# A change to a kernel

A Trainium2 kernel in raw Bass. Each change is traced through the code before it is run; then its result is given, and at the end why.

## The inputs

From the reference program:

~~~python
kernel_name = 'mk_seq_preln_d1_jaxref_r2_fc97ed'
_drawn_inputs = setup_inputs
def setup_inputs(seed: int=0):
    np.random.seed(seed)
    _w = jnp.asarray
    def _L0_attn_setup():
        import jax, jax.numpy as jnp
        import numpy as np
        EPS = 1e-08
        def unit_projection(x):
            f = jnp.fft.fft(x)
            f = f / (jnp.abs(f) + EPS)
            return jnp.fft.ifft(f).real
        def bind(a, b):
            return jnp.fft.ifft(jnp.fft.fft(a) * jnp.fft.fft(b)).real
        def unbind(s, a):
            return jnp.fft.ifft(jnp.fft.fft(s) * jnp.conj(jnp.fft.fft(a))).real
        key = jax.random.key(seed)
        B, S, D = (4, 2048, 512)
        ks = jax.random.split(key, 7)
        scale = 1.0 / np.sqrt(D)
        x = jax.random.normal(ks[0], (B, S, D), dtype=jnp.float32)
        Wq = jax.random.uniform(ks[1], (D, D), jnp.float32, -scale, scale)
        bq = jax.random.uniform(ks[2], (D,), jnp.float32, -scale, scale)
        Wk = jax.random.uniform(ks[3], (D, D), jnp.float32, -scale, scale)
        bk = jax.random.uniform(ks[4], (D,), jnp.float32, -scale, scale)
        Wv = jax.random.uniform(ks[5], (D, D), jnp.float32, -scale, scale)
        bv = jax.random.uniform(ks[6], (D,), jnp.float32, -scale, scale)
        return {'x': x, 'Wq': Wq, 'bq': bq, 'Wk': Wk, 'bk': bk, 'Wv': Wv, 'bv': bv}
    _L0_attn_in = _L0_attn_setup()
    def _L0_ffn_setup():
        import jax, jax.numpy as jnp
        import numpy as np
        DIM = 512
        DEPTH = 7
        PAR = 8
        N_NODES = 2 ** (DEPTH + 1) - 1
        WIDTH = PAR * N_NODES
        key = jax.random.key(seed)
        k1, k2, k3, k4 = jax.random.split(key, 4)
        init_k = float(np.sqrt(1.0 / DIM))
        init_k2 = float(np.sqrt(1.0 / ((DEPTH + 1) * PAR)))
        oldx = jax.random.normal(k1, (4, 1024, DIM), dtype=jnp.float32)
        W_in = jax.random.uniform(k2, (WIDTH, DIM), jnp.float32, -init_k, init_k)
        b_in = jax.random.uniform(k3, (WIDTH,), jnp.float32, -init_k, init_k)
        W_out = jax.random.uniform(k4, (DIM, WIDTH), jnp.float32, -init_k2, init_k2)
        return {'oldx': oldx, 'W_in': W_in, 'b_in': b_in, 'W_out': W_out}
    _L0_ffn_in = _L0_ffn_setup()
    _d = {'L0_attn_x': _L0_attn_in['x'], 'L0_attn_Wq': _L0_attn_in['Wq'], 'L0_attn_bq': _L0_attn_in['bq'], 'L0_attn_Wk': _L0_attn_in['Wk'], 'L0_attn_bk': _L0_attn_in['bk'], 'L0_attn_Wv': _L0_attn_in['Wv'], 'L0_attn_bv': _L0_attn_in['bv'], 'L0_ffn_W_in': _L0_ffn_in['W_in'], 'L0_ffn_b_in': _L0_ffn_in['b_in'], 'L0_ffn_W_out': _L0_ffn_in['W_out']}
    _x0 = _d['L0_attn_x']
    _d['L0_attn_x'] = jax.random.normal(jax.random.fold_in(jax.random.key(seed), 1), (2, 4096, 512), dtype=_x0.dtype)
    del _x0
    return _d
def setup_inputs(seed=0):
    import zlib
    import numpy as np
    out = dict(_drawn_inputs(seed))
    spreads = {}
    factors = {'L0_ffn_b_in': 5.354}
    for name, (base, spread) in spreads.items():
        noise = np.random.default_rng([zlib.crc32(name.encode()), seed]).standard_normal(out[name].shape)
        drawn = base * np.exp(spread * noise) if base else spread * noise
        out[name] = jnp.asarray(drawn.astype(out[name].dtype))
    for name, factor in factors.items():
        out[name] = (out[name] * factor).astype(out[name].dtype)
    return out
~~~

## The kernel

This version passes the check below. Parts that the changes do not touch are left out, as marked.

~~~python
from contextlib import ExitStack
import concourse.bass as bass
from concourse import mybir
P = 128
D = 512
KT = D // P
SEQ = 4096
TOK = 8192
T = 256
J = T // P
NB = TOK // T
SEQ_BLOCKS = SEQ // T
TREES = 8
NODES = 255
INNER = 127
GATHERED = (0, 1, 2)
LEAVES = len(GATHERED)
ROUNDS = ((0, 1, 2),)
ROUND_OF = {g: rnd for rnd, part in enumerate(ROUNDS) for g in part}
COLUMN = {}
for _t in range(TREES):
    for _c in range(1 if _t in GATHERED else 2):
        COLUMN[_t, _c] = len(COLUMN)
DENSE = len(COLUMN)
WIDTH = DENSE * P
ROW, ROW_BIAS, ROW_OUT = 1028, 512, 516
HB = D // 2
QI = D // 4 - 1
INSIDE = [*range(1, QI + 1, 2), *range(2, QI + 1, 2)]
ODDS = (QI + 1) // 2
MIRRORED = ([m for m in INSIDE] + [HB - m for m in INSIDE] + [D - m for m in INSIDE] + [HB + m for m in INSIDE]
            + [0, D // 4, HB, 3 * D // 4])
HALVES = ([D // 4, *range(1, QI + 1)], [0, *(HB - m for m in range(1, QI + 1))],
          [3 * D // 4, *(D - m for m in range(1, QI + 1))], [HB, *(HB + m for m in range(1, QI + 1))])
FOLD_ROWS = [e for part in HALVES for e in part]
EVEN_COLS = HB + 1
COS_EVEN, COS_ODD = slice(0, QI + 2), slice(QI + 2, 2 * QI + 3)
SIN_ODD, SIN_EVEN = slice(2 * QI + 3, 3 * QI + 4), slice(3 * QI + 4, D)
ALU = mybir.AluOpType
ACT = mybir.ActivationFunctionType
F32 = mybir.dt.float32
F16 = mybir.dt.float16
BF16 = mybir.dt.bfloat16
U32 = mybir.dt.uint32
I32 = mybir.dt.int32
AX_X = mybir.AxisListType.X
RMAX = bass.bass_isa.ReduceOp.max
X_SCALE = 2.0 ** 11
LN_EPS = 1e-5
UNIT_EPS = 1e-8
ROOT_DOWN = 2.0 ** -28
ONE_EXP = 1 << 23
LEAST_EXP = 89
TOP = 14
A_DOWN = 2.0 ** -10
OFF_PATH = 2.0 ** 71
HELD = 4
TABLE_SCALE = 2.0 ** 14
IDFT_SCALE = 2.0 / D / TABLE_SCALE
K, V, Q, G_IN, G_OUT = range(5)
GROUPS = 5
PIECES = 4
FOLD_RING = 5
WARM = 30
ARENA = 26392
def build(nc, x, wk, wv, wq, b_kvq, w_in_t, b_in_t, w_out_t, dft, eye, table_hi, table_lo, running_d,
          path_d, flags, keep_d, leaf_rows, leaf_ids, out):
    with ExitStack() as ctx:
        def sb(name, shape, dt=F32):
            return ctx.enter_context(nc.sbuf_tensor(name, shape, dt))
        def sem(name):
            return ctx.enter_context(nc.semaphore(name))
        wf_hi = sb("wf_hi", [P, 3, KT, D], F16)
        wf_lo = sb("wf_lo", [P, 3, KT, D], F16)
        win_mem = sb("win_mem", [P, KT * WIDTH])
        wout_mem = sb("wout_mem", [P, DENSE * D])
        half = KT * WIDTH // 2
        win_hi = win_mem[:, 0:half].bitcast(F16).rearrange("p (k w) -> p k w", k=KT)
        win_lo = win_mem[:, half:].bitcast(F16).rearrange("p (k w) -> p k w", k=KT)
        wout_hi = wout_mem[:, 0:half].bitcast(F16).rearrange("p (m d) -> p m d", d=D)
        wout_lo = wout_mem[:, half:].bitcast(F16).rearrange("p (m d) -> p m d", d=D)
        tab_hi = sb("tab_hi", [P, D], F16)
        tab_lo = sb("tab_lo", [P, D], F16)
        running = sb("running", [P, 2 * P + 3])
        upper, full, row_of = running[:, 0:P], running[:, P:2 * P], running[0:96, 2 * P:2 * P + 3]
        path = sb("path", [P, 2 * P], F16)
        flag = sb("flag", [P, 2])
        keep = sb("keep", [P, NB + 1])
        bias_f = sb("bias_f", [P, KT, 3])
        bias_im0 = sb("bias_im0", [P, 3])
        bias_in = sb("bias_in", [P, 2, TREES])
        thr = sb("thr", [P, TREES])
        eps_s = sb("eps_s", [P, 3])
        eps_sp = sb("eps_sp", [P, J, 3])
        ln_eps = sb("ln_eps", [P, 1])
        root_warm = sb("root_warm", [P, 1])
        s_logit = sb("s_logit", [P, 1])
        s_act = sb("s_act", [P, 1])
        s_out = sb("s_out", [P, 1])
        off = sb("off", [P, 1])
        off_inv = sb("off_inv", [P, 1])
        one = sb("one", [P, 1])
        leaf_id = sb("leaf_id", [P, LEAVES], F16)
        on_leaf = sb("on_leaf", [P, LEAVES, T], F16)
        leaf_row = sb("leaf_row", [P, LEAVES, J], U32)
        leaf_dot = sb("leaf_dot", [P, LEAVES, J])
        leaf_act = sb("leaf_act", [P, LEAVES, J])
        mx = sb("mx", [P, GROUPS, 16])
        top = sb("top", [1, GROUPS])
        mxp = sb("mxp", [P, GROUPS])
        mxa = sb("mxa", [P, GROUPS])
        sc = sb("sc", [P, GROUPS])
        inv = sb("inv", [P, GROUPS])
        arena = sb("arena", [P, ARENA])
        spot = [0]
        def take(words):
            spot[0] += words
            return arena[:, spot[0] - words:spot[0]]
        raw = take(3 * 4 * T).rearrange("p (x c t) -> p x c t", x=3, c=4)
        sq = take(4 * T).rearrange("p (c t) -> p c t", c=4)
        mag = take(3 * 2 * T).rearrange("p (x c t) -> p x c t", x=3, c=2)
        prod = take(8 * T).rearrange("p (m c t) -> p m c t", m=4, c=2)
        cum = take(4 * T).rearrange("p (c t) -> p c t", c=4)
        z_hi = take(2 * T).bitcast(F16).rearrange("p (c t) -> p c t", c=4)
        z_lo = take(2 * T).bitcast(F16).rearrange("p (c t) -> p c t", c=4)
        x1 = take(J * D).rearrange("p (j d) -> p j d", j=J)
        kept = take(J * D).rearrange("p (j d) -> p j d", j=J)
        abs_s = arena[:, spot[0] - 2 * J * D:spot[0]]
        xa = take(J * D).rearrange("p (j d) -> p j d", j=J)
        xr = take(J * D).rearrange("p (j d) -> p j d", j=J)
        xn1 = take(J * D).rearrange("p (j d) -> p j d", j=J)
        xt = take(4 * T).bitcast(F16).rearrange("p (j h k t) -> p j h k t", j=J, h=2, k=KT)
        ffn_spot = spot[0]
        a_hi = take(DENSE * T // 2).bitcast(F16).rearrange("p (m t) -> p m t", m=DENSE)
        a_lo = take(DENSE * T // 2).bitcast(F16).rearrange("p (m t) -> p m t", m=DENSE)
        fetched = take(LEAVES * J * ROW).rearrange("p (g j w) -> p g j w", g=LEAVES, j=J)
        x2t = take(4 * T).bitcast(F16).rearrange("p (j h k t) -> p j h k t", j=J, h=2, k=KT)
        y = fetched[:, LEAVES - 1, :, 0:D]
        xn_pair = sb("xn_pair", [P, J, 2, D], F16)
        odd = sb("odd", [P, J, 2 * QI + 2])
        fold = sb("fold", [P, 4 * QI])
        dec = sb("dec", [P, HELD, T], BF16)
        sp_raw = sb("sp_raw", [96, T])
        sp_den = sb("sp_den", [P, J, 3])
        sp_hat = sb("sp_hat", [P, J, 3])
        sp_kv = sb("sp_kv", [P, 2 * J + 1])
        sp_z = sb("sp_z", [P, J])
        sp_carry = sb("sp_carry", [P, 1])
        carry = sb("carry", [P, 4])
        nb1 = sb("nb1", [P, J])
        st1 = sb("st1", [P, J, 6])
        mv1 = sb("mv1", [P, J, 2])
        rs1 = sb("rs1", [P, J])
        st2 = sb("st2", [P, J, 6])
        mv2 = sb("mv2", [P, J, 2])
        rs2 = sb("rs2", [P, J])
        ffn_mem = arena[:, ffn_spot:ffn_spot + DENSE * D]
        wout_s = ffn_mem
        wnat_s = win_mem[:, 0:6144].rearrange("p (x k d) -> p x k d", x=3, k=KT)
        late = ffn_spot + DENSE * D
        dft_s = arena[:, late:late + 1024].rearrange("p (k f) -> p k f", k=2)
        ident = arena[:, late + 1024:late + 1024 + P]
        ones = arena[:, late + 1024 + P:late + 1024 + 2 * P]
        win_s = wout_mem[:, :]
        w_even = arena[:, 0:3072].rearrange("p (x k d) -> p x k d", x=3, k=2)
        w_odd = arena[:, 3072:6144].rearrange("p (x k d) -> p x k d", x=3, k=2)
        b_nat = sb("b_nat", [P, KT, 3])
        b_pair = sb("b_pair", [P, 2, 2, 3])
        fb_s = sb("fb_s", [P, KT, 3])
        bank_p = [ctx.enter_context(nc.psum_tensor(f"bank_p{n}", [P, D], F32)) for n in range(2)]
        bank_l = [ctx.enter_context(nc.psum_tensor(f"bank_l{n}", [P, D], F32)) for n in range(4)]
        bank_i = [ctx.enter_context(nc.psum_tensor(f"bank_i{n}", [P, D], F32)) for n in range(J)]
        xn2 = [bank_i[j][:, :] for j in range(J)]
        total = [bank_l[2 + j][:, :] for j in range(J)]
        sp_rows = bank_p[1][:, 0:3 * J].rearrange("p (j q) -> p j q", q=3)
        sp_sums = bank_p[1][:, 8:8 + J + 1]
        sp_size = bank_p[1][:, 16:16 + 3 * J].rearrange("p (j q) -> p j q", q=3)
        fold_bank = [*bank_l[0:3], *bank_i]
        const_in = sem("const_in")
        dft_in = sem("dft_in")
        proj_in = [sem(f"proj_in{q}") for q in range(3)]
        win_in = sem("win_in")
        flag_in = sem("flag_in")
        wout_in = sem("wout_in")
        cleared = sem("cleared")
        b_pair_ready = sem("b_pair_ready")
        even_ready = sem("even_ready")
        odd_rows_ready = [sem(f"odd_rows_ready{q}") for q in range(3)]
        fold_full = sem("fold_full")
        biases_scaled = sem("biases_scaled")
        ffn_consts_done = sem("ffn_consts_done")
        fb_full = sem("fb_full")
        fb_copied = sem("fb_copied")
        rows_summed = sem("rows_summed")
        bias_peaks_ready = sem("bias_peaks_ready")
        bias_peak_ready = sem("bias_peak_ready")
        peak_ready = sem("peak_ready")
        bound_full = sem("bound_full")
        grp_all = sem("grp_all")
        grp_step = sem("grp_step")
        scaled = sem("scaled")
        consts_done = sem("consts_done")
        wf_hi_done = sem("wf_hi_done")
        wf_lo_done = sem("wf_lo_done")
        win_hi_done = sem("win_hi_done")
        win_lo_done = sem("win_lo_done")
        wout_hi_done = sem("wout_hi_done")
        wout_lo_done = sem("wout_lo_done")
        x_loaded = sem("x_loaded")
        xr_ready = sem("xr_ready")
# ... lines 211 to 281 left out
        def steps(eng, first, step, last=None):
            first()
            step(0, True, True)
            with eng.Fori(1, NB - 2) as i:
                step(i, True, True)
            step(NB - 2, True, False)
            step(NB - 1, False, False)
            if last is not None:
                last()
        def chunks(flat):
            w = flat.shape[1] // PIECES
            return [flat[:, c * w:(c + 1) * w] for c in range(PIECES)]
        N_CONST = 6
# ... lines 295 to 298 left out
            def transpose(j, dst, done):
                sp.dma_start_transpose(out=dst[:, j].rearrange("p h k t -> p (h k) t"),
                                       in_=xn_pair[:, j].rearrange("p h d -> p (h d)")).then_inc(done, 16)
# ... lines 302 to 335 left out
            def held(value):
                return value if isinstance(value, int) else sp.snap(sp.to_reg(value))
# ... lines 338 to 373 left out
        def _(pe):
# ... lines 375 to 408 left out
            def peaks_in_row(g):
                pe.wait_ge(peak_ready, 2 * (g - G_IN) + 1)
                pe.matmul(bank_l[3][0:1, 0:P], mxp[:, g:g + 1], ident[:, :], start=True, stop=True).then_inc(bound_full, 1)
            def peak_to_all(g):
                pe.wait_ge(peak_ready, 2 * (g - G_IN) + 2)
                pe.matmul(bank_l[3][:, 0:1], ones[0:1, :], top[0:1, g:g + 1], start=True, stop=True).then_inc(bound_full, 1)
# ... lines 415 to 420 left out
            def project(n, q):
                for part, emptied in enumerate((raw_re, raw_im)):
# ... lines 423 to 439 left out
                    last.then_inc(proj_full, 1)
            def logits(i, t, c):
                if c == 0 and t == 0:
                    pe.wait_ge(x2t_ready, 16 * J * (i + 1))
                    if isinstance(i, int) and i == 0:
                        pe.wait_ge(win_hi_done, PIECES)
                        pe.wait_ge(win_lo_done, PIECES)
                        pe.wait_ge(grp_all, GROUPS)
                if c == 0 and t >= 4:
                    pe.wait_ge(a_lo_ready, TREES * i + t - 3)
                elif c == 0 and (not isinstance(i, int) or i):
                    if t < J:
                        pe.wait_ge(y_ready, J * (i - 1) + t + 1)
                    else:
                        pe.wait_ge(leaf_added, LEAVES * i)
                w = COLUMN[t, c] * P
                for k in range(KT):
                    for m, (a, b) in enumerate(((win_hi, 0), (win_hi, 1), (win_lo, 0))):
                        mm = pe.matmul(bank_l[t % 4][:, c * T:(c + 1) * T], a[:, k, w:w + P], x2t[:, :, b, k, :],
                                       start=(c == 0 and k == 0 and m == 0),
                                       stop=((t, c + 1) not in COLUMN and k == KT - 1 and m == 2))
                if (t, c + 1) not in COLUMN:
                    mm.then_inc(logit_full, 1)
            def counts(i, t):
                pe.wait_ge(dec_ready, TREES * i + t + 1)
                for c in range(2):
                    mm = pe.matmul(bank_l[t % 4][:, c * T:(c + 1) * T], path[:, c * P:(c + 1) * P],
                                   dec[:, t % HELD, :], start=False, stop=(c == 1), skip_group_check=True)
                mm.then_inc(count_full, 1)
            def nyquist_rows(n):
                pe.wait_ge(raw_im, 3 * n + 3)
                for j in range(J):
                    mm = pe.matmul(sp_rows[:, j, :], sp_raw[:, j * P:(j + 1) * P], row_of, start=True, stop=True)
                mm.then_inc(sp_rows_full, 1)
            def nyquist_sums(n):
                pe.wait_ge(sp_kv_ready, n + 1)
                pe.matmul(sp_sums[:, 0:3], upper, sp_kv[:, 0:3], start=True, stop=False)
                pe.matmul(sp_sums[:, 0:3], full, sp_kv[:, 2:5], start=False, stop=True).then_inc(sp_sums_full, 1)
            def leaf_rows_of(i, rnd):
                if rnd:
                    pe.wait_ge(leaf_row_ready, len(ROUNDS) * i + rnd)
                for g in ROUNDS[rnd]:
                    pe.wait_ge(leaf_ready, LEAVES * i + g + 1)
                    for j in range(J):
                        mm = pe.matmul(bank_p[0][:, J * g + j:J * g + j + 1], on_leaf[:, g, j * P:(j + 1) * P],
                                       leaf_id[:, g:g + 1], start=True, stop=True)
                mm.then_inc(leaf_row_full, 1)
# ... lines 487 to 501 left out
                                           start=(m == 0 and a is a_hi and w is wout_hi),
                                           stop=(m == DENSE - 1 and a is a_lo))
                if trees[-1] == TREES - 1:
                    mm.then_inc(out_full, 1)
            def transform_back(i):
                n = i + 1
                pe.wait_ge(z_hi_ready, 2 * n + 2)
                pe.wait_ge(z_lo_ready, 2 * n + 2)
                pe.wait_ge(leaf_row_ready, len(ROUNDS) * (i + 1))
                pe.wait_ge(sp_carry_ready, n + 1)
                pe.wait_ge(x2t_ready, 16 * J * (i + 1))
                pe.wait_ge(xn2_kept, J * (i + 1))
                for j in range(J):
                    inverse_transform(j)
            def inverse_transform(j):
                tok = slice(j * P, (j + 1) * P)
                for c, cols in ((0, COS_EVEN), (1, COS_ODD), (2, SIN_EVEN), (3, SIN_ODD)):
                    pairs = [(z_hi[:, c, tok], tab_hi[:, cols]), (z_hi[:, c, tok], tab_lo[:, cols]),
                             (z_lo[:, c, tok], tab_hi[:, cols])]
                    last = products(bank_i[j][:, cols], pairs, None)
                last.then_inc(idft_full, 1)
            def warm_up():
                for _ in range(WARM):
                    pe.matmul(bank_l[3][:, 0:P], ones[:, :], ones[:, :], start=True, stop=True)
            def first():
                pe.wait_ge(cleared, 1)
                warm_up()
                pe.wait_ge(dft_in, 16 * 2)
                fold_tile(K, 0)
                bound_of(K)
                fold_tile(K, 1)
                fold_tile(K, 2)
                bound_of(V)
                bias_fold()
                fold_tile(K, 3)
                for m in range(KT):
                    fold_tile(V, m)
                bound_of(Q)
                pe.wait_ge(xt_ready, 16 * J)
                project(0, K)
                fold_tile(Q, 0)
                fold_tile(Q, 1)
                project(0, V)
                fold_tile(Q, 2)
                fold_tile(Q, 3)
                project(0, Q)
                pe.wait_ge(const_in, 16 * N_CONST)
                nyquist_rows(0)
                pe.wait_ge(win_in, 16 * 3)
                peaks_in_row(G_IN)
                peak_to_all(G_IN)
                nyquist_sums(0)
                pe.wait_ge(z_hi_ready, 2)
                pe.wait_ge(z_lo_ready, 2)
                pe.wait_ge(sp_carry_ready, 1)
                for j in range(J):
                    inverse_transform(j)
            def step(i, attn, nxt):
                n = i + 1
                if attn:
                    project(n, K)
                    project(n, V)
                if isinstance(i, int) and i == 0:
                    peaks_in_row(G_OUT)
                    peak_to_all(G_OUT)
                if attn:
                    project(n, Q)
                logits(i, 0, 0)
                logits(i, 1, 0)
                counts(i, 0)
                if attn:
                    nyquist_rows(n)
                logits(i, 2, 0)
                logits(i, 3, 0)
                counts(i, 1)
                counts(i, 2)
                logits(i, 3, 1)
                logits(i, 4, 0)
                leaf_rows_of(i, 0)
                counts(i, 3)
                logits(i, 4, 1)
                logits(i, 5, 0)
                counts(i, 4)
                logits(i, 5, 1)
                logits(i, 6, 0)
                logits(i, 6, 1)
                logits(i, 7, 0)
                logits(i, 7, 1)
                counts(i, 5)
                counts(i, 6)
                if attn:
                    nyquist_sums(n)
                down(i, 0, range(TREES))
                down(i, 1, range(0, 6))
                if attn:
                    transform_back(i)
                down(i, 1, range(6, TREES))
            steps(pe, first, step)
        @block.scalar
        def _(act):
            def std(n, mv, rs, have, done):
                act.wait_ge(have, J * (n + 1))
                act.activation(rs[:, :], mv[:, :, 1], ACT.Sqrt, bias=ln_eps[:, 0:1],
                               scale=X_SCALE ** -2).then_inc(done, 1)
            def shifted(n):
                act.wait_ge(ln1_shift, n - 1)
                act.wait_ge(xn1_lo_ready, J * n)
                for j in range(J):
                    act.activation(xn1[:, j, :], xa[:, j, :], ACT.Identity, bias=nb1[:, j:j + 1],
                                   scale=rs1[:, j:j + 1]).then_inc(ln1_done, 1)
            def nyquist_size(n):
                act.wait_ge(sp_rows_full, n + 1)
                act.activation(sp_size, sp_rows, ACT.Abs).then_inc(sp_abs_ready, 1)
            def z_high(n):
                act.wait_ge(z_sum, n + 1)
                act.activation(z_hi[:, 0:2, :], prod[:, 0], ACT.Copy).then_inc(z_hi_ready, 1)
                act.activation(z_hi[:, 2:4, :], prod[:, 2], ACT.Copy).then_inc(z_hi_ready, 1)
            def high(n, xn, normalised, done):
                for j in range(J):
                    act.wait_ge(normalised, J * n + j + 1)
                    act.activation(xn_pair[:, j, 0, :], xn[:, j, :], ACT.Copy).then_inc(done, 1)
            def high2(n, j):
                act.wait_ge(ln2_done, J * n + j + 1)
                act.activation(xn_pair[:, j, 0, :], xn2[j], ACT.Copy).then_inc(xn2_hi_ready, 1)
            def keep_row(n, j):
                if not isinstance(n, int) or n:
                    act.wait_ge(leaf_dot_ready, LEAVES * n)
                act.wait_ge(xn2_lo_ready, J * n + j + 1)
                act.activation(kept[:, j, :], xn2[j], ACT.Copy).then_inc(xn2_kept, 1)
            def begin_total(i, j):
                act.wait_ge(a_lo_ready, TREES * i + 7 + j)
                act.activation(total[j], x1[:, j, :], ACT.Copy).then_inc(total_begun, 1)
            def odd_copy(n, j):
                if not isinstance(n, int) or n:
                    act.wait_ge(x1_unfolded, J * (n - 1) + j + 1)
                act.wait_ge(idft_full, J * n + j + 1)
                act.activation(odd[:, j, :], bank_i[j][:, COS_ODD.start:SIN_ODD.stop],
                               ACT.Copy).then_inc(odd_ready, 1)
            def evac_re(n, q):
                act.wait_ge(proj_full, 6 * n + 2 * q + 1)
                for c in range(2):
                    ins = act.activation(raw[:, q, c, :], bank_p[0][:, c * T:(c + 1) * T], ACT.Identity,
                                         bias=bias_f[:, c, q:q + 1])
                ins.then_inc(raw_re, 1)
            def evac_im(n, q):
                act.wait_ge(proj_full, 6 * n + 2 * q + 2)
                if q == 0 and (not isinstance(n, int) or n):
                    act.wait_ge(sp_rows_full, n)
                act.activation(sp_raw[32 * q:32 * q + 1, :], bank_p[1][0:1, 0:T], ACT.Identity,
                               bias=bias_f[0:1, 2, q:q + 1])
# ... lines 652 to 661 left out
            def root(n, q):
                act.wait_ge(ss_ready, 3 * n + q + 1)
                act.activation(mag[:, q], mag[:, q], ACT.Sqrt).then_inc(root_ready, 1)
            def leaf(i, g):
                act.wait_ge(count_full, TREES * i + GATHERED[g] + 1)
                if not isinstance(i, int) or i:
                    act.wait_ge(leaf_row_full, len(ROUNDS) * i)
                act.activation(on_leaf[:, g, :], bank_l[GATHERED[g] % 4][:, T:2 * T], ACT.Relu, bias=one[:, 0:1],
                               scale=off_inv[:, 0:1]).then_inc(leaf_ready, 1)
            def leaf_row_copy(i, rnd):
                act.wait_ge(leaf_row_full, len(ROUNDS) * i + rnd + 1)
                if not isinstance(i, int) or i:
                    for g in ROUNDS[rnd]:
                        act.wait_ge(leaf_fetched[g], 16 * J * i)
                g, n = ROUNDS[rnd][0], len(ROUNDS[rnd])
                act.activation(leaf_row[:, g:g + n, :].rearrange("p g j -> p (g j)"),
                               bank_p[0][:, J * g:J * (g + n)], ACT.Copy).then_inc(leaf_row_ready, 1)
            def leaf_silu(i, g):
                act.wait_ge(leaf_dot_ready, LEAVES * i + g + 1)
                if not isinstance(i, int) or i:
                    act.wait_ge(leaf_added, LEAVES * (i - 1) + g + 1)
                for j in range(J):
                    ins = act.activation(leaf_act[:, g, j:j + 1], leaf_dot[:, g, j:j + 1], ACT.Silu,
                                         bias=fetched[:, g, j, ROW_BIAS:ROW_BIAS + 1], scale=1.0 / X_SCALE)
                ins.then_inc(leaf_act_ready, 1)
            def silu(i, t):
                act.wait_ge(count_full, TREES * i + t + 1)
                for c in [c for c in range(2) if (t, c) in COLUMN]:
                    ins = act.activation(bank_l[t % 4][:, c * T:(c + 1) * T], bank_l[t % 4][:, c * T:(c + 1) * T],
                                         ACT.Silu, bias=bias_in[:, c, t:t + 1], scale=s_logit[:, 0:1])
                ins.then_inc(act_ready, 1)
            def act_high(i, t):
                act.wait_ge(act_ready, TREES * i + t + 1)
                if t == 0 and (not isinstance(i, int) or i):
                    act.wait_ge(out_full, J * i)
                m, wide = COLUMN[t, 0], 1 if t in GATHERED else 2
                act.activation(a_hi[:, m:m + wide, :],
                               bank_l[t % 4][:, 0:wide * T].rearrange("p (c t) -> p c t", c=wide), ACT.Copy,
                               scale=s_act[:, 0:1]).then_inc(a_hi_ready, 1)
            def weight_high(src, dst, g, done):
                act.wait_ge(scaled, g + 1)
                act.activation(dst, src, ACT.Copy, scale=sc[:, g:g + 1]).then_inc(done, 1)
            def fold_high(g):
                q, m = g // KT, g % KT
                act.wait_ge(fold_full, g + 1)
                weight_high(fold_bank[g % FOLD_RING][:, :], wf_hi[:, q, m, :], q, wf_hi_done)
# ... lines 708 to 718 left out
            def abs_rows(src, width, column, pieces):
                if pieces:
                    act.wait_ge(rows_summed, pieces)
                act.activation(abs_s[:, 0:width], src, ACT.Abs, accum_out=column).then_inc(rows_summed, 1)
            def projection_rows(q):
                act.wait_ge(proj_in[q], 16)
                abs_rows(wnat_s[:, q].rearrange("p k d -> p (k d)"), KT * D, mx[:, q, 0:1], q)
            def win_rows(c):
                act.wait_ge(win_in, 16 * 3)
                abs_rows(chunks(win_s)[c], WIDTH, mx[:, G_IN, c:c + 1], 3 + c)
            def wout_rows(c):
                act.wait_ge(wout_in, 16)
                abs_rows(chunks(wout_s)[c], WIDTH, mx[:, G_OUT, c:c + 1], 3 + PIECES + c)
# ... lines 732 to 750 left out
                win_rows(0)
                win_rows(1)
                evac_re(0, V)
                evac_im(0, V)
                square(0, V)
                fold_high(2 * KT + 1)
                root(0, V)
                fold_high(2 * KT + 2)
                win_rows(2)
                fold_high(2 * KT + 3)
                win_rows(3)
                std(1, mv1, rs1, ln1_mv, ln1_std)
                evac_re(0, Q)
                evac_im(0, Q)
                square(0, Q)
                root(0, Q)
                nyquist_size(0)
                win_high(0)
                win_high(1)
                for c in range(PIECES):
                    wout_rows(c)
                act.wait_ge(z_sum, 1)
                act.activation(z_hi[:, 0:2, :], prod[:, 0], ACT.Copy).then_inc(z_hi_ready, 1)
                act.activation(z_hi[:, 2:4, :], prod[:, 2], ACT.Copy).then_inc(z_hi_ready, 1)
                act.wait_ge(xt_ready, 16 * J)
                high(1, xn1, ln1_done, xn1_hi_ready)
                win_high(2)
                win_high(3)
            def step(i, attn, nxt):
                n = i + 1
                odd_copy(i, 0)
                odd_copy(i, 1)
                act.activation(root_warm[:, :], ln_eps[:, :], ACT.Sqrt)
                if attn:
                    evac_re(n, K)
                    evac_im(n, K)
                    square(n, K)
                std(i, mv2, rs2, ln2_mv, ln2_std)
                if attn:
                    evac_re(n, V)
                    evac_im(n, V)
                if attn:
                    act.wait_ge(xt_ready, 16 * J * (n + 1))
                high2(i, 0)
                high2(i, 1)
                keep_row(i, 0)
                keep_row(i, 1)
                if attn:
                    root(n, K)
                    square(n, V)
                    evac_re(n, Q)
                    root(n, V)
                    evac_im(n, Q)
                    square(n, Q)
                if nxt:
                    std(n + 1, mv1, rs1, ln1_mv, ln1_std)
                if attn:
                    root(n, Q)
                if isinstance(i, int) and i == 0:
                    for c in range(PIECES):
                        wout_high(c)
                if isinstance(i, int) and i == 0:
                    act.wait_ge(ffn_consts_done, 1)
                    act.wait_ge(wout_lo_done, PIECES)
                silu(i, 0)
                leaf(i, 0)
                act_high(i, 0)
                silu(i, 1)
                if attn:
                    nyquist_size(n)
                leaf(i, 1)
                act_high(i, 1)
                silu(i, 2)
                leaf(i, 2)
                act_high(i, 2)
                leaf_row_copy(i, 0)
                silu(i, 3)
                act_high(i, 3)
                silu(i, 4)
                if nxt:
                    shifted(n + 1)
                    act.wait_ge(x2t_ready, 16 * J * (i + 1))
                    high(n + 1, xn1, ln1_done, xn1_hi_ready)
                act_high(i, 4)
                silu(i, 5)
                silu(i, 6)
                act_high(i, 5)
                act_high(i, 6)
                silu(i, 7)
                act_high(i, 7)
                begin_total(i, 0)
                begin_total(i, 1)
                if attn:
                    z_high(n)
                leaf_silu(i, 0)
                leaf_silu(i, 1)
                leaf_silu(i, 2)
            steps(act, first, step)
        @block.gpsimd
        def _(pool):
            pool.memset(ones[:, :], 1.0).then_inc(cleared, 1)
            pool.memset(one[:, :], 1.0)
            pool.memset(ln_eps[:, :], LN_EPS * X_SCALE ** -2).then_inc(cleared, 1)
            pool.memset(sp_raw[:, :], 1.0)
            pool.memset(carry[:, :], 0.0)
            pool.memset(sp_kv[:, :], 0.0)
            pool.memset(sp_carry[:, :], 0.0).then_inc(cleared, 1)
            def sum_squares(n, q):
                pool.wait_ge(sq_ready, 3 * n + q + 1)
                pool.tensor_tensor(mag[:, q].rearrange("p c t -> p (c t)"), sq[:, 0:2].rearrange("p c t -> p (c t)"), sq[:, 2:4].rearrange("p c t -> p (c t)"), ALU.add).then_inc(ss_ready, 1)
            def add_eps(n, q):
                pool.wait_ge(consts_done, 1)
                pool.wait_ge(root_ready, 3 * n + q + 1)
                pool.tensor_scalar(mag[:, q], mag[:, q], eps_s[:, q:q + 1], 1.0 / ROOT_DOWN, ALU.add,
                                   ALU.mult).then_inc(den_ready, 1)
            def q_unit(n):
                pool.wait_ge(rinv_ready, 2 * n + 2)
                pool.tensor_tensor(raw[:, Q, 0:2], raw[:, Q, 0:2], mag[:, Q], ALU.mult)
                pool.tensor_tensor(raw[:, Q, 2:4], raw[:, Q, 2:4], mag[:, Q], ALU.mult).then_inc(q_hat_ready, 1)
            def bind(n):
                pool.wait_ge(k_hat_ready, n + 1)
                kr, ki, vr, vi = raw[:, K, 0:2], raw[:, K, 2:4], raw[:, V, 0:2], raw[:, V, 2:4]
                if not isinstance(n, int) or n:
                    pool.wait_ge(z_hi_ready, 2 * n)
                    pool.wait_ge(z_lo_ready, 2 * n)
                pool.tensor_tensor(prod[:, 0], kr, vr, ALU.mult)
                pool.tensor_tensor(prod[:, 1], ki, vi, ALU.mult)
                pool.tensor_tensor(prod[:, 2], kr, vi, ALU.mult)
                pool.tensor_tensor(prod[:, 3], ki, vr, ALU.mult).then_inc(bound, 1)
            def unbind(n):
                pool.wait_ge(cum_ready, n + 1)
                pool.wait_ge(q_hat_ready, n + 1)
                qr, qi, sr, si = raw[:, Q, 0:2], raw[:, Q, 2:4], cum[:, 0:2], cum[:, 2:4]
                pool.tensor_tensor(prod[:, 0], sr, qr, ALU.mult).then_inc(z_prod, 1)
                pool.wait_ge(z_prod, 4 * n + 1)
                pool.tensor_tensor(prod[:, 1], si, qi, ALU.mult).then_inc(z_prod, 1)
                pool.wait_ge(z_prod, 4 * n + 2)
                pool.tensor_tensor(prod[:, 2], si, qr, ALU.mult).then_inc(z_prod, 1)
                pool.wait_ge(z_prod, 4 * n + 3)
                pool.tensor_tensor(prod[:, 3], sr, qi, ALU.mult).then_inc(z_prod, 1)
            def z_sums(n):
                pool.wait_ge(z_prod, 4 * n + 4)
                pool.tensor_tensor(prod[:, 0], prod[:, 0], prod[:, 1], ALU.add)
                pool.tensor_tensor(prod[:, 2], prod[:, 2], prod[:, 3], ALU.subtract).then_inc(z_sum, 1)
            def z_low(n, h):
                pool.wait_ge(z_sum, n + 1)
                pool.wait_ge(z_hi_ready, 2 * n + h + 1)
                part = slice(2 * h, 2 * h + 2)
                pool.tensor_tensor(z_lo[:, part], prod[:, 2 * h], z_hi[:, part], ALU.subtract).then_inc(z_lo_ready, 1)
            def first():
                for q in (V, Q):
                    pool.wait_ge(proj_in[q], 16)
                    pool.tensor_tensor(w_odd[:, q], wnat_s[:, q, 0:2], wnat_s[:, q, 2:4],
                                       ALU.subtract).then_inc(odd_rows_ready[q], 1)
                sum_squares(0, K)
                add_eps(0, K)
                sum_squares(0, V)
                sum_squares(0, Q)
                add_eps(0, Q)
                q_unit(0)
            def held(value):
                return value if isinstance(value, int) else pool.snap(pool.to_reg(value))
            def fetch(i, g):
                known, added, stored = held(len(ROUNDS) * i + ROUND_OF[g] + 1), held(LEAVES * i), held(16 * J * i)
                pool.wait_ge(consts_done, 1)
                pool.wait_ge(leaf_row_ready, known)
                if not isinstance(i, int) or i:
                    pool.wait_ge(leaf_added, added)
                    if g == LEAVES - 1:
                        pool.wait_ge(y_stored, stored)
# ... lines 921 to 943 left out
        def _(dve):
# ... lines 945 to 960 left out
            def next_stats(n):
                dve.wait_ge(x_loaded, 16 * (n + 1))
                stats(n, xa, st1, mv1, ln1_stat, ln1_mv)
# ... lines 964 to 969 left out
            def low_of(n, j, xn, have, done):
                dve.wait_ge(have, J * n + j + 1)
                dve.tensor_tensor(xn_pair[:, j, 1, :], xn[:, j, :], xn_pair[:, j, 0, :],
                                  ALU.subtract).then_inc(done, 1)
            def low(n, xn, have, done):
                for j in range(J):
                    low_of(n, j, xn, have, done)
# ... lines 977 to 983 left out
            def low2(n):
                for j in range(J):
                    dve.wait_ge(xn2_hi_ready, J * n + j + 1)
                    dve.tensor_tensor(xn_pair[:, j, 1, :], xn2[j], xn_pair[:, j, 0, :],
                                      ALU.subtract).then_inc(xn2_lo_ready, 1)
# ... lines 989 to 994 left out
            def stats2(n):
                dve.wait_ge(x1_ready, J * n + J)
                stats(n, x1, st2, mv2, ln2_stat, ln2_mv)
            def q_inverse(n, h):
                dve.wait_ge(den_ready, 2 * n + 2)
                dve.reciprocal(mag[:, Q, h], mag[:, Q, h]).then_inc(rinv_ready, 1)
# ... lines 1001 to 1005 left out
            def kv_inverse(n, h):
                dve.wait_ge(kv_den_ready, n + 1)
                dve.reciprocal(mag[:, V, h], mag[:, V, h]).then_inc(kv_rinv_ready, 1)
# ... lines 1009 to 1014 left out
            def nyquist_den(n):
                dve.wait_ge(sp_abs_ready, n + 1)
                dve.tensor_tensor(sp_den[:, :, :], sp_size, eps_sp[:, :, :], ALU.add).then_inc(sp_den_ready, 1)
            def nyquist_inverse(n):
                dve.wait_ge(sp_den_ready, n + 1)
                dve.reciprocal(sp_den[:, :, :], sp_den[:, :, :]).then_inc(sp_inv_ready, 1)
            def nyquist_unit(n):
                dve.wait_ge(sp_inv_ready, n + 1)
                dve.tensor_tensor(sp_hat[:, :, :], sp_rows, sp_den[:, :, :], ALU.mult).then_inc(sp_hat_ready, 1)
# ... lines 1024 to 1033 left out
            def nyquist_carry(n):
                dve.wait_ge(sp_z_ready, n + 1)
                dve.tensor_scalar(sp_carry[:, :], sp_sums[:, J:J + 1], sp_carry[:, 0:1], keep[:, bass.ds(n + 1, 1)],
                                  ALU.add, ALU.mult).then_inc(sp_carry_ready, 1)
# ... lines 1038 to 1060 left out
            def act_low(i, t):
                dve.wait_ge(a_hi_ready, TREES * i + t + 1)
                wide = 1 if t in GATHERED else 2
                m = slice(COLUMN[t, 0], COLUMN[t, 0] + wide)
                dve.scalar_tensor_tensor(out=a_lo[:, m, :],
                                         in0=bank_l[t % 4][:, 0:wide * T].rearrange("p (c t) -> p c t", c=wide),
                                         scalar=s_act[:, 0:1], in1=a_hi[:, m, :], op0=ALU.mult,
                                         op1=ALU.subtract).then_inc(a_lo_ready, 1)
            def leaf_dots(i, g):
                dve.wait_ge(leaf_fetched[g], 16 * J * (i + 1))
                dve.wait_ge(xn2_kept, J * (i + 1))
                if not isinstance(i, int) or i:
                    dve.wait_ge(leaf_act_ready, LEAVES * (i - 1) + g + 1)
                for j in range(J):
                    row = fetched[:, g, j, 0:D]
                    ins = dve.scalar_tensor_tensor(out=row, in0=row, scalar=1.0, in1=kept[:, j, :], op0=ALU.mult,
                                                   op1=ALU.mult, accum_out=leaf_dot[:, g, j:j + 1])
                ins.then_inc(leaf_dot_ready, 1)
            def leaf_add(i, g):
                dve.wait_ge(leaf_act_ready, LEAVES * i + g + 1)
                if g:
                    dve.wait_ge(leaf_added, LEAVES * i + g)
                else:
                    dve.wait_ge(total_begun, J * (i + 1))
                for j in range(J):
                    to = y[:, j, :] if g == LEAVES - 1 else total[j]
                    ins = dve.scalar_tensor_tensor(out=to, in0=fetched[:, g, j, ROW_OUT:ROW_OUT + D],
                                                   scalar=leaf_act[:, g, j:j + 1], in1=total[j], op0=ALU.mult,
                                                   op1=ALU.add)
                ins.then_inc(leaf_added, 1)
# ... lines 1091 to 1117 left out
            def result(i, j):
                dve.wait_ge(out_full, J * i + j + 1)
                dve.wait_ge(leaf_added, LEAVES * (i + 1))
                dve.scalar_tensor_tensor(out=y[:, j, :], in0=bank_l[j][:, :], scalar=s_out[:, 0:1], in1=y[:, j, :],
                                         op0=ALU.mult, op1=ALU.add).then_inc(y_ready, 1)
            def even_rows(q):
                dve.wait_ge(proj_in[q], 16)
                dve.tensor_tensor(w_even[:, q], wnat_s[:, q, 0:2], wnat_s[:, q, 2:4], ALU.add).then_inc(even_ready, 1)
            def peak_of(g, n):
                dve.tensor_reduce(mxp[:, g:g + 1], mx[:, g, 0:n], AX_X, ALU.max).then_inc(peak_ready, 1)
            def peak_row(g):
                dve.wait_ge(bound_full, 3 + 2 * (g - G_IN) + 1)
                dve.tensor_reduce(top[0:1, g:g + 1], bank_l[3][0:1, 0:P], AX_X, ALU.max).then_inc(peak_ready, 1)
# ... lines 1131 to 1156 left out
            def win_low(c):
                weight_low(chunks(win_s)[c], chunks(win_hi.rearrange("p k w -> p (k w)"))[c],
                           chunks(win_lo.rearrange("p k w -> p (k w)"))[c], G_IN, win_hi_done, c + 1, win_lo_done)
# ... lines 1160 to 1228 left out
                fold_low(1)
                scale_group(V)
                fold_low(2)
                dve.wait_ge(fb_full, 1)
                fb = bank_p[0][:, 0:6 * KT].rearrange("p (f s q) -> p f s q", s=2, q=3)
                dve.tensor_copy(fb_s[:, 0:2, :], fb[:, 0:2, 0, :])
                dve.tensor_copy(fb_s[:, 2:4, :], fb[:, 2:4, 1, :]).then_inc(fb_copied, 1)
                dve.wait_ge(fb_copied, 1)
                dve.tensor_copy(fb_s[0:1, 2, :], fb[0:1, 2, 0, :]).then_inc(fb_copied, 1)
                even_rows(Q)
                fold_low(3)
                fold_low(4)
                scale_group(Q)
                dve.wait_ge(fb_copied, 2)
                bias_constants()
                fold_low(5)
                fold_low(6)
                fold_low(7)
                dve.wait_ge(win_in, 16 * 3)
                dve.tensor_reduce(mx[:, G_IN, PIECES:PIECES + 1], bias_in[:, :, :].rearrange("p c t -> p (c t)"), AX_X,
                                  ALU.max, apply_absolute_value=True).then_inc(bias_peak_ready, 1)
                dve.wait_ge(x_loaded, 16 * 2)
                stats(1, xa, st1, mv1, ln1_stat, ln1_mv)
                fold_low(2 * KT)
                fold_low(2 * KT + 1)
                kv_denominator(0)
                kv_inverse(0, 0)
                kv_inverse(0, 1)
                fold_low(2 * KT + 2)
                fold_low(2 * KT + 3)
                k_scale(0)
                first_bind()
                running_sum(0)
                q_inverse(0, 0)
                q_inverse(0, 1)
                dve.wait_ge(bias_peak_ready, 1)
                dve.wait_ge(rows_summed, 3 + PIECES)
                peak_of(G_IN, PIECES + 1)
                peak_row(G_IN)
                scale_group(G_IN)
                nyquist_den(0)
                nyquist_inverse(0)
                nyquist_unit(0)
                nyquist_bind(0)
                win_low(0)
                win_low(1)
                first_unbind()
                normalise(1, xa, xn1, mv1, rs1, ln1_std, ln1_rstd, ln1_done)
                dve.wait_ge(const_in, 16 * N_CONST)
                carries(0)
                nyquist_unbind(0)
                nyquist_carry(0)
                first_z_low()
                low(1, xn1, xn1_hi_ready, xn1_lo_ready)
                win_low(2)
                win_low(3)
                dve.wait_ge(rows_summed, 3 + 2 * PIECES)
                peak_of(G_OUT, PIECES)
                peak_row(G_OUT)
                scale_group(G_OUT)
                feed_forward_constants()
            def step(i, attn, nxt):
                n = i + 1
                begun = not isinstance(i, int) or i > 0
                residual_of(i, 0)
                residual_of(i, 1)
                stats2(i)
                if begun:
                    leaf_add(i - 1, 0)
                normalise2(i)
                low2(i)
                if begun:
                    leaf_add(i - 1, 1)
                    leaf_add(i - 1, 2)
                    result(i - 1, 0)
                    result(i - 1, 1)
                if nxt:
                    next_stats(n + 1)
                if attn:
                    kv_denominator(n)
                    kv_inverse(n, 0)
                decide(i, 0)
                if attn:
                    kv_inverse(n, 1)
                    k_scale(n)
                if isinstance(i, int) and i == 0:
                    for c in range(PIECES):
                        wout_low(c)
                decide(i, 1)
                decide(i, 2)
                act_low(i, 0)
                if attn:
                    nyquist_den(n)
                decide(i, 3)
                act_low(i, 1)
                if attn:
                    nyquist_inverse(n)
                    q_inverse(n, 0)
                act_low(i, 2)
                decide(i, 4)
                if attn:
                    q_inverse(n, 1)
                    nyquist_unit(n)
                act_low(i, 3)
                if nxt:
                    scale_and_shift(n + 1)
                if attn:
                    running_sum(n)
                    nyquist_bind(n)
                if nxt:
                    low_of(n + 1, 0, xn1, xn1_hi_ready, xn1_lo_ready)
                decide(i, 5)
                decide(i, 6)
                act_low(i, 4)
                decide(i, 7)
                if nxt:
                    low_of(n + 1, 1, xn1, xn1_hi_ready, xn1_lo_ready)
                act_low(i, 5)
                if attn:
                    carries(n)
                act_low(i, 6)
                act_low(i, 7)
                if attn:
                    nyquist_unbind(n)
                    nyquist_carry(n)
                leaf_dots(i, 0)
                leaf_dots(i, 1)
                leaf_dots(i, 2)
            def last():
                for g in range(LEAVES):
                    leaf_add(NB - 1, g)
                result(NB - 1, 0)
                result(NB - 1, 1)
            steps(dve, first, step, last)
def constants():
    import numpy as np
    k = np.concatenate([np.arange(0, HB, 2), np.arange(1, HB, 2)])
    n = np.array(FOLD_ROWS[:HB])
    ang = 2 * np.pi * ((n[:, None] * k[None, :]) % D) / D
    fwd = np.concatenate([np.cos(ang), -np.sin(ang)], 1)
    fwd[:, HB] = np.where(n % 2 == 0, 1.0, -1.0)
    fwd[P, P:HB] = 0.0
    inside, even, odd = INSIDE, k[:P], k[P:]
    def angles(f, m):
        return 2 * np.pi * ((f[:, None] * np.asarray(m)[None, :]) % D) / D
    ends = [0, D // 4]
    cos_even = np.cos(angles(even, [*inside, *ends]))
    cos_even[0] *= 0.5
    back = np.concatenate([cos_even, np.cos(angles(odd, [*inside, 0])), -np.sin(angles(odd, [D // 4, *inside])),
                           -np.sin(angles(even, inside))], 1) * TABLE_SCALE
    hi = back.astype(np.float16)
    lo = (back - hi.astype(np.float64)).astype(np.float16)
    running = np.zeros((P, 2 * P + 3), np.float32)
    running[:, 0:P] = np.triu(np.full((P, P), 0.5 * TABLE_SCALE))
    running[:, P:2 * P] = 0.5 * TABLE_SCALE
    for q in (Q, K, V):
        running[32 * q, 2 * P + q] = 1.0
    path = np.zeros((P, 2 * P), np.float16)
    for node in range(NODES):
        col = node if node < INNER else node + 1
        at, rights = node, 0
        while at:
            up = (at - 1) // 2
            right = at == 2 * up + 2
            path[up, col] = 1.0 if right else -1.0
            rights += right
            at = up
        path[INNER, col] = -rights
    path[INNER, INNER] = -1.0
    flags = np.zeros((P, 2), np.float32)
    flags[1:, 0] = 1.0
    flags[INNER, 1] = 1.0
    keep = np.ones((P, NB + 1), np.float32)
    keep[:, ::SEQ_BLOCKS] = 0.0
    return {"dft": fwd.astype(np.float32), "eye": np.eye(P, dtype=np.float32), "table_hi": hi, "table_lo": lo, "running": running,
            "path": path, "flags": flags, "keep": keep}
def leaf_tables(w_in, b_in, w_out):
    import numpy as np
    rows = np.zeros((LEAVES, P, ROW), np.float32)
    for g, t in enumerate(GATHERED):
        nodes = slice(t * NODES + INNER, (t + 1) * NODES)
        rows[g, :, 0:D] = w_in[nodes][:, MIRRORED]
        rows[g, :, ROW_BIAS] = b_in[nodes]
        rows[g, :, ROW_OUT:ROW_OUT + D] = w_out[MIRRORED][:, nodes].T
    ids = np.arange(P)[:, None] + P * np.arange(LEAVES)[None, :]
    return rows.reshape(LEAVES * P, ROW), ids.astype(np.float16)
def kernel(L0_attn_x, L0_attn_Wq, L0_attn_bq, L0_attn_Wk, L0_attn_bk, L0_attn_Wv, L0_attn_bv, L0_ffn_W_in,
           L0_ffn_b_in, L0_ffn_W_out):
    import numpy as np
    import concourse.bacc as bacc
    from concourse.bass_utils import run_bass_kernel_spmd
    def tile_columns(b):
        return np.ascontiguousarray(np.asarray(b).reshape(D)[FOLD_ROWS].reshape(KT, P).T)
    def padded(w):
        return np.insert(w, INNER, 0, axis=-1)
    def dense(w):
        return np.concatenate([w[:, t, c * P:(c + 1) * P] for t, c in COLUMN], 1)
    x = np.asarray(L0_attn_x)
    arrays = {
        "x": np.ascontiguousarray(x.reshape(TOK, D)[:, MIRRORED]),
        "wk": np.ascontiguousarray(np.asarray(L0_attn_Wk)[FOLD_ROWS][:, MIRRORED]),
# ... lines 1430 to 1441 left out
    aps = [nc.dram_tensor(f"in_{name}", a.shape, mybir.dt.from_np(a.dtype), kind="ExternalInput").ap()
           for name, a in arrays.items()]
    out = nc.dram_tensor("out", (TOK, D), F32, kind="ExternalOutput").ap()
# ... lines 1445 to 1450 left out
~~~

## The check

Each version is built for the chip and then run in the instruction-level simulator with its race detector on. The run must end, and the outputs must be finite and agree with the reference within bounds. A version can fail by a data race, a semaphore race, a deadlock, NaN or inf, wrong values, a read of memory that it has not written, or a refusal by the build. The simulator fills memory that was never written with NaN and refuses most reads of bytes that still belong to an earlier tile. The race detector takes semaphore waits and drains, with what follows from them, as order. Queue order serves between TensorE's matmuls and transposes, except in the row-tile case below; on another engine it does not order a compute instruction's write after an earlier compute instruction's read, whatever the distance. It also counts as data races, when nothing orders them, two engines on one PSUM bank and 32-partition quadrant, reads included; two matmuls from different row tiles of one tiling mode into one bank and quadrant; and two Pool instructions in which different Q7 cores both read or both write the same 16 partitions, the cores being counted from each operand's start partition. A wait on an engine's compute instruction covers its earlier compute instructions. Most reads of SBUF or PSUM bytes last written under another tensor's name are refused, padding included.

## Change 1, to the kernel above

~~~diff
--- before.py
+++ after.py
@@ -13,9 +13,9 @@
 TREES = 8
 NODES = 255
 INNER = 127
-GATHERED = (0, 1, 2)
+GATHERED = (0, 1)
 LEAVES = len(GATHERED)
-ROUNDS = ((0, 1, 2),)
+ROUNDS = ((0, 1),)
 ROUND_OF = {g: rnd for rnd, part in enumerate(ROUNDS) for g in part}
 COLUMN = {}
 for _t in range(TREES):
@@ -62,7 +62,7 @@
 PIECES = 4
 FOLD_RING = 5
 WARM = 30
-ARENA = 26392
+ARENA = 25320
 def build(nc, x, wk, wv, wq, b_kvq, w_in_t, b_in_t, w_out_t, dft, eye, table_hi, table_lo, running_d,
           path_d, flags, keep_d, leaf_rows, leaf_ids, out):
     with ExitStack() as ctx:
@@ -134,6 +134,7 @@
         a_hi = take(DENSE * T // 2).bitcast(F16).rearrange("p (m t) -> p m t", m=DENSE)
         a_lo = take(DENSE * T // 2).bitcast(F16).rearrange("p (m t) -> p m t", m=DENSE)
         fetched = take(LEAVES * J * ROW).rearrange("p (g j w) -> p g j w", g=LEAVES, j=J)
+        take(728)
         x2t = take(4 * T).bitcast(F16).rearrange("p (j h k t) -> p j h k t", j=J, h=2, k=KT)
         y = fetched[:, LEAVES - 1, :, 0:D]
         xn_pair = sb("xn_pair", [P, J, 2, D], F16)
@@ -572,10 +573,11 @@
                 if attn:
                     nyquist_rows(n)
                 logits(i, 2, 0)
+                logits(i, 2, 1)
                 logits(i, 3, 0)
+                logits(i, 3, 1)
                 counts(i, 1)
                 counts(i, 2)
-                logits(i, 3, 1)
                 logits(i, 4, 0)
                 leaf_rows_of(i, 0)
                 counts(i, 3)
@@ -821,7 +823,6 @@
                 leaf(i, 1)
                 act_high(i, 1)
                 silu(i, 2)
-                leaf(i, 2)
                 act_high(i, 2)
                 leaf_row_copy(i, 0)
                 silu(i, 3)
@@ -844,7 +845,6 @@
                     z_high(n)
                 leaf_silu(i, 0)
                 leaf_silu(i, 1)
-                leaf_silu(i, 2)
             steps(act, first, step)
         @block.gpsimd
         def _(pool):
@@ -1299,7 +1299,6 @@
                 low2(i)
                 if begun:
                     leaf_add(i - 1, 1)
-                    leaf_add(i - 1, 2)
                     result(i - 1, 0)
                     result(i - 1, 1)
                 if nxt:
@@ -1353,7 +1352,6 @@
                     nyquist_carry(n)
                 leaf_dots(i, 0)
                 leaf_dots(i, 1)
-                leaf_dots(i, 2)
             def last():
                 for g in range(LEAVES):
                     leaf_add(NB - 1, g)
~~~

### Trace

1. Hunks in order.
- `GATHERED = (0, 1)` and `ROUNDS = ((0, 1),)`: LEAVES 3 → 2, DENSE 13 → 14, WIDTH 1664 → 1792. This resizes win_mem, wout_mem, a_hi, a_lo, fetched and the leaf tensors.
- `ARENA = 25320` and `take(728)`: x2t moves.
- PE: `logits(i, 2, 1)` is added and `logits(i, 3, 1)` moves ahead of counts 1 and 2 (banks 2 and 3, logit_full).
- ACT: `leaf(i, 2)` and `leaf_silu(i, 2)` go (leaf_ready, leaf_act_ready).
- DVE: `leaf_add(i - 1, 2)` and `leaf_dots(i, 2)` go (leaf_added, leaf_dot_ready).

2. Arena sum. Takes through xt: 3072+1024+1536+2048+1024+512+512+1024·6 = 15872 = ffn_spot. a_hi and a_lo take 1792 each → 19456. fetched takes 2·2·1028 = 4112 → 23568. The pad gives 24296, and x2t ends at 25320 = ARENA. Exact fit. SBUF: the weights grow 4096 bytes, the arena shrinks 4288 and on_leaf 512. The total does not grow.

3. Do the setup views still fit? `wout_s` is 15872..23040, dft_s 23040..24064, ident ..24192, ones 24192..24320. x2t starts at 24296, so its first 24 words are now the last 24 of ones. Formerly ones ended at 23808, inside fetched. This is a real new alias, so its order matters.

4. The printed reads of ones are `warm_up` and `peak_to_all`. The last is `peak_to_all(G_OUT)` in step 0, reading `ones[0:1, :]`, the shared words included. x2t is filled by the SP transpose of the xn2 pair. That pair's low half comes from `low2(0)`, which DVE reaches only after `peak_row(G_OUT)` (bound_full 6) and `scale_group(G_OUT)`. The latter's body is left out; it has to take the result in bank_l[3][:, 0:1], completed by the seventh bound_full. PE issues that matmul without needing x2t: `logits(0, 0, 0)`, with its x2t_ready wait, comes later. So the chain is matmul, bound_full, DVE scale, xn2_lo_ready, transpose, and there is no cycle. The later reads of x2t see transposed data. Both names are views of the tensor arena, so no foreign-name read arises.

5. Transpose alignment: the Trainium skill (DMA: Bandwidth & Descriptors) asks for 32 bytes in SBUF. 24296·4 = 97184 = 32·3037, and the arena length 101280 = 32·3165 keeps xn_pair's relative alignment. The offsets add no misalignment.

6. Weight views: half = 4·1792/2 = 3584 words = 7168 F16 = KT·WIDTH = 14·512. `wnat_s` needs 6144 of 7168. A piece is 7168/4 = 1792 = WIDTH, and abs_s has 2048. Shapes agree.

7. Tree 2 in PSUM. `logits(i,2,0)` has start at k=0, m=0 and clears bank 2's bits. c=1 has start False and overwrites columns 256..511. Counts then accumulate in both halves, since the bits are set. stop and logit_full come only with c=1, because (2,1) is in COLUMN. The logit_full sequence stays trees 0,1,2,3. silu covers both halves; act_high and act_low use wide 2 at columns 2..3. Tree 7 ends at column 13 = DENSE-1.

8. Can the moved `logits(i,3,1)` deadlock? It carries no wait; (3,0) waits leaf_added 2i. At i=0 there is none; at i=1 it is 2 and at i=31 it is 62, met by leaf_add(i-1,1), which precedes decide(i,0) on DVE. counts 1 and 2 need dec_ready 8i+2 and 8i+3, whose logits are already issued. Bank 2's next user, tree 6, waits a_lo_ready 8i+3, after all tree 2 readers. decide is left out.

9. Leaf counts per step: leaf_ready 2, leaf_dot_ready 2, leaf_act_ready 2, leaf_added 2. leaf_rows_of waits 2i+1 and 2i+2, met by leaf 0 and 1; counts(1) is issued earlier. keep_row waits 2n and result waits 2(i+1): at the end 64, from `for g in range(LEAVES)`. leaf_rows_of writes bank_p[0] after leaf(i,1), which ACT issues after evac_re(n,Q); its leaf_ready wait covers that read.

10. y is now fetched slot 1. leaf_add(i,1) reads columns 516..1027 of it and writes 0..511, after leaf_act_ready, which follows leaf_dots(i,1). g=1 waits leaf_added 2i+1. result waits 2(i+1) before reading y. Refilling slot 1 waits leaf_added 2i and y_stored 32i, as `g == LEAVES - 1` now selects it. The rest of fetch is left out.

11. Values: rows and ids iterate over GATHERED and LEAVES, `dense` over COLUMN, so tree 2's leaf columns are packed where logits reads them. Ids reach 255, exact in F16.

12. No fault follows from the printed lines. The riskiest access is the x2t write over the tail of ones, expected to be closed by DVE's `scale_group(G_OUT)` preceding `low2(0)`. The unseen wait inside it is the remaining risk. The forecast is a pass.

Verdict before the run: it passes the check (chance of passing: 86 in 100).

### Result

The version passed the check.

## Why change 1 passed

A near version deadlocked:

~~~text
DeadlockException: Deadlock detected!
simulate(): machine quiescent with 52 timeline(s) still parked — deadlock:
  core 0 I-2584: parked on SemWait { wait: SyncWait { sync_type: semaphore, id: 192, ant_name: Some("count_full"), wait_mode: sem_ge_imm, wait_value: Some(4), wait_reg: None }, receive_overhead_ns: 8 }
  core 0 I-3120: parked on SemWait { wait: SyncWait { sync_type: semaphore, id: 152, ant_name: Some("rinv_ready"), wait_mode: sem_ge_imm, wait_value: Some(4), wait_reg: None }, receive_overhead_ns: 35 }
[cut]
~~~

From that version to this one:

~~~diff
--- before.py
+++ after.py
@@ -576,4 +576,5 @@
                 logits(i, 2, 1)
                 logits(i, 3, 0)
+                logits(i, 3, 1)
                 counts(i, 1)
                 counts(i, 2)
~~~

The easiest break is in PE's `step`. Tree 3 is not gathered, so `COLUMN` holds (3, 1), and `mm.then_inc(logit_full, 1)` fires for that tree only in `logits(i, 3, 1)`. The change takes this call out of its old place after `counts(i, 2)`. The line `logits(i, 3, 1)` after `logits(i, 3, 0)` puts it back.

The near version lacks the call. In trip 0 `logit_full` gets 3 increments, for trees 0 to 2. The next would come from `logits(0, 4, 1)`, which stands behind `counts(0, 3)` on PE. That call waits `dec_ready` 4, which `decide(0, 3)` has to supply. Its body is left out; likely it waits for the fourth `logit_full`.

The message fits this loop. The parked `count_full` 4 is the wait of `silu(0, 3)`. The parked `rinv_ready` 4 is that of Pool's `q_unit(1)`, 2·1+2. Its `q_inverse(1, 0)` and `q_inverse(1, 1)` come behind `decide(i, 3)` in DVE's `step`.

In the passing version both halves of tree 3 come before `counts(i, 1)`, with no wait at c = 1, so the fourth increment depends on no later decision. The rule comes from the code: a wait needs its increment issued ahead of whatever wait on the same engine as the increment depends on it.

The trace in hindsight. The forecast was right. Steps 7 and 8 decided it: step 7 keeps the `logit_full` order at trees 0, 1, 2, 3, and step 8 finds that `logits(i, 3, 1)` carries no wait. Recounted: x2t spans 24296 to 25320, ones spans 24192 to 24320 (24 shared words), and the waits are 2i for `leaf_added` and 8i+3 for tree 6. Steps 4, 8 and 10 rested in part on the left-out bodies of `scale_group`, `decide` and `fetch`. The pass settles those doubts for the simulator; behaviour on a chip is not run.

To carry over. When a change reorders or splits the per-half matmul calls of a tree, check that the one half carrying the semaphore increment is still issued, and ahead of the first wait on the same engine that depends on it.
